# A change to a kernel

A Trainium2 kernel in raw Bass. Each change is traced through the code before it is run; then its result is given, and at the end why.

## The inputs

From the reference program:

~~~python
kernel_name = 'mk_macaron_d2_jaxref_r8_7e9cab'
~~~

The reference program's inputs, by name, type and shape:

~~~text
L0_attn_q: float32 [16, 512, 128]
L0_attn_Wq: float32 [128, 1024]
L0_attn_Wk: float32 [128, 512]
L0_attn_Wv: float32 [128, 512]
L0_attn_Wo: float32 [1024, 128]
L0_ffn_theta: float32 [128, 128]
L0_ffn_phi: float32 [128, 128]
L0_ffn_theta_noise: float32 [128, 128]
L0_ffn_phi_noise: float32 [128, 128]
L1_attn_W_in: float32 [128, 1056]
L1_attn_A_log: float32 [32]
L1_attn_dt_bias: float32 [32]
L1_attn_B_norm_bias: float32 [1, 64]
L1_attn_C_norm_bias: float32 [1, 64]
L1_attn_W_out: float32 [256, 128]
L1_ffn_gate_w: float32 [8, 128]
L1_ffn_gate_b: float32 [8]
L1_ffn_expert_w: float32 [8, 128, 128]
L1_ffn_expert_b: float32 [8, 128]
~~~

## The kernel

This version passes the check below. Parts that the changes do not touch are left out, as marked.

~~~python
from contextlib import ExitStack
import numpy as np
import concourse.bass as bass
from concourse import mybir
F32 = mybir.dt.float32
F16 = mybir.dt.float16
U32 = mybir.dt.uint32
ALU = mybir.AluOpType
ACT = mybir.ActivationFunctionType
AX = mybir.AxisListType.X
P = 128
BATCH, SEQ, D = 16, 512, 128
NT = SEQ // P
HEADS, KVD, DH = 16, 512, 32
NG = 4
EXPERTS, TOPK = 8, 2
# ... lines 17 to 22 left out
        th = (np.float32(1.0) / np.power(np.float32(1250), np.arange(0, dim, 2, dtype=np.float32) / np.float32(dim))).astype(np.float32)
# ... lines 24 to 43 left out
def attention_phase(nc, q_in, x3_out, w, cnt_acc):
    with ExitStack() as ctx:
        def sb(name, shape, dt=F32):
            return ctx.enter_context(nc.sbuf_tensor(name, shape, dt))
# ... lines 48 to 51 left out
        stats = sb("stats", [P, 8, 6])
        mv = sb("mv", [P, 8, 2])
        veps = sb("veps", [P, 8])
        rstd = sb("rstd", [P, 8])
        xn = sb("xn", [P, 8, D])
# ... lines 57 to 76 left out
        gl = sb("gl", [P, NT, EXPERTS])
# ... lines 78 to 81 left out
        ps = ctx.enter_context(nc.psum_tensor("ps", [P, 8, 512], F32))
# ... lines 83 to 85 left out
        S = {n: ctx.enter_context(nc.semaphore("a_" + n)) for n in names}
# ... lines 87 to 96 left out
        AT = {"stats1": 0, "aggr1": 2, "xn1": 5, "turn1": 8, "evac1": 9, "ffn": 11, "squares": 13,
              "ffn_b": 15, "squares_b": 17, "sqrt": 20, "resid": 22, "stats2": 24, "aggr2": 26,
              "xn2": 29, "turn2": 32, "evac2": 33, "gate": 34, "gate_in": 35, "gate_top": 36, "gate_count": 37}
# ... lines 100 to 103 left out
        def iteration(i, par, new, mid, att, old, prefetch):
# ... lines 105 to 113 left out
            with nc.Block(no_gpsimd_drain=True) as block:
# ... lines 115 to 148 left out
                    def mark(ins):
                        done[0] += 1
                        ins.then_inc(S["dve"], 1)
                        return done[0]
# ... lines 153 to 161 left out
                    def normalise(src, lap, part):
                        if part == 0:
                            dve.wait_ge(S["rstd"], lap)
                            if lap == 2:
                                dve.wait_ge(S["xT"], 1)
                        for t in tiles[3 * part:3 * part + 3]:
                            ins = v.tensor_scalar(xn[:, t, :], src(t), mv[:, t, 0:1], rstd[:, t:t + 1],
                                                  ALU.subtract, ALU.mult)
                            if t == tiles[-1]:
                                ins.then_inc(S["xn"], 1)
# ... lines 172 to 345 left out
                def _(pe):
                    mm = nc.tensor.matmul
                    def transposes(lap):
                        pe.wait_ge(S["xn"], lap)
                        if lap == 2:
                            pe.wait_ge(S["sq"], nt // 2)
                        for hf in halves:
                            for t in range(NT):
                                ins = nc.tensor.transpose(ps[:, 4 + hf, P * t:P * t + P], xn[:, NT * hf + t, :],
                                                          w["ident"][:, :])
                        ins.then_inc(S["xT"], 1)
                    def ffn(k):
# ... lines 358 to 365 left out
                    def gate():
# ... lines 367 to 371 left out
                    def project(p, c):
                        kq, g = p // NG, p % NG
                        if c == 0:
                            if p == 0:
                                pe.wait_ge(S["xnT"], 2)
                                if old:
                                    pe.wait_ge(S["gate_read"], 1)
                            else:
                                pe.wait_ge(S["pair_free"], p)
                        wt = w["wq"][:, g, c, :] if kq == 0 else w["wk"][:, c, P * g:P * g + P]
                        mm(ps[:, 4 + c, :], wt, xnTn[:, par], start=True, stop=True).then_inc(S["pair"], 1)
# ... lines 383 to 393 left out
                    def scores(s, t):
# ... lines 395 to 408 left out
                    def values(s):
                        j, kt = s // NT, s % NT
                        pe.wait_ge(S["exp"], NG * (s + 1))
                        if kt == 0 and j:
                            pe.wait_ge(S["den"], j)
                        for g in range(NG):
                            h = NG * g + j
                            mm(ps[DH * g:DH * g + DH, 6, :], vt[:, kt, DH * h:DH * h + DH], pr[:, s % 2, g, :],
                               start=kt == 0, stop=kt == NT - 1, skip_group_check=True)
# ... lines 418 to 486 left out
        def roles(i):
            return dict(new=i < BATCH, mid=1 <= i <= BATCH, att=2 <= i <= BATCH + 1, old=3 <= i, prefetch=i < BATCH - 1)
# ... lines 489 to 511 left out
def layout_p1(x):
    wk = np.asarray(x["L0_attn_Wk"])
    wo = np.asarray(x["L0_attn_Wo"]).reshape(NG, NG, DH, 2, D)
# ... lines 515 to 526 left out
    sb = lambda name, shape, dt=F32: ctx.enter_context(nc.sbuf_tensor(name, shape, dt))
# ... lines 528 to 555 left out
                v.tensor_tensor(w["wo"][:, :, :], wo2[:, :, 0, :], wo2[:, :, 1, :], ALU.add)
# ... lines 557 to 566 left out
N_STATE, R, HP, M_HEADS = 64, 2, 8, 32
D_INNER = M_HEADS * HP
BLK = 32
RMS_EPS = 1e-6
# ... lines 571 to 574 left out
def decay_sums():
    j, m = np.arange(P)[:, None], np.arange(P)[None, :]
    mid = BLK * (m // BLK) + BLK // 2 - 1
    sums = [((j > m) & (j <= mid)) * 1.0 - ((j > mid) & (j <= m)) * 1.0]
# ... lines 579 to 592 left out
def layout_p2(x):
    w = np.asarray(x["L1_attn_W_in"])
    z, xr, rest, th = w[:, :256], w[:, 256:768], w[:, 768:1024], w[:, 1024:]
# ... lines 596 to 606 left out
    sb = lambda name, shape: ctx.enter_context(nc.sbuf_tensor(name, shape, F32))
    w = {"w_in": sb("w_in", [P, 1056]), "w_out": sb("w_out", [P, 2, D]), "a_log": sb("a_log", [P, NT, M_HEADS]),
         "dt_bias": sb("dt_bias", [P, NT, M_HEADS]), "bc_bias": sb("bc_bias", [P, 3, N_STATE]),
         "ew": sb("ew", [P, EXPERTS, D]), "eb": sb("eb", [P, EXPERTS]), "sums": sb("sums", [P, 8, P]),
         "moves": sb("moves", [P, 4, P]), "masks": sb("masks", [P, 2, P]),
         "ident": sb("ident1", [P, P]), "gwT": sb("gwT1", [P, EXPERTS]),
         "gate_b": sb("gate_b1", [P, NT, EXPERTS]), "iota": sb("iota1", [P, NT, EXPERTS])}
# ... lines 614 to 637 left out
def expert_weights(nc, tag, w, cnt_acc, ew):
    with ExitStack() as tmp:
# ... lines 640 to 642 left out
        with nc.Block(no_gpsimd_drain=True) as block:
# ... lines 644 to 647 left out
            def _(dve):
# ... lines 649 to 654 left out
                wait(v.tensor_reduce(share[:, :], pc[:, :].rearrange("p (a e) -> p e a", e=EXPERTS), AX, ALU.add))
                wait(v.tensor_scalar(share[:, :], share[:, :], 0.5 / (BATCH * SEQ * TOPK), None, ALU.mult))
                v.tensor_tensor(ew["w"][:, :, :], w["ew"][:, :, :],
                                share[:, :].rearrange("p (e o) -> p e o", o=1).to_broadcast([P, EXPERTS, D]), ALU.mult)
                wait(v.tensor_tensor(ew["posb"][:, :], w["eb"][:, :], share[:, :], ALU.mult))
                v.tensor_reduce(ew["sumb_all"][:, :], ew["posb"][:, :], AX, ALU.add)
                v.tensor_reduce(ew["sumb"][:, :], ew["posb"][:, 0:EXPERTS:2], AX, ALU.add)
                wait(v.tensor_scalar(ew["negb"][:, :], ew["posb"][:, :], -1.0, None, ALU.mult))
# ... lines 663 to 678 stand in the diff
        dt_raw, lam_raw = bcdl[:, :, 3 * N_STATE:3 * N_STATE + M_HEADS], bcdl[:, :, 256 - M_HEADS:256]
        t_dt, dt = sb("t_dt", [P, NT, M_HEADS]), sb("dt", [P, NT, M_HEADS])
        lam, gam, bet = sb("lam", [P, NT, M_HEADS]), sb("gam", [P, NT, M_HEADS]), sb("bet", [P, NT, M_HEADS])
        wgt, lda, md = sb("wgt", [P, NT, M_HEADS]), sb("lda", [P, NT, M_HEADS]), sb("md", [P, NT])
# ... lines 683 to 691 left out
        bt = sb("bt", [P, 2, NT, 2, P])
        gs, gt = (sb(n, [P, 2, NT, R, P]) for n in ("gs", "gt"))
        gdp, gd = sb("gdp", [P, NT, R, N_STATE]), sb("gd", [P, 2, NT, R])
        zero = sb("zero", [BLK, BLK])
# ... lines 696 to 722 stand in the diff
                def _(sp):
                    if prefetch:
# ... lines 725 to 734 stand in the diff
                @block.vector
                def _(dve):
                    v, done = nc.vector, [0]
                    def mark(ins):
                        done[0] += 1
                        ins.then_inc(S["dve"], 1)
                        return done[0]
                    def wait(ins):
                        dve.wait_ge(S["dve"], mark(ins))
                    def statistics(src, k, var):
                        for t in range(NT):
                            n = mark(v.bn_stats(stats[:, k, t, :], src[:, t, :]))
                        dve.wait_ge(S["dve"], n)
                        for t in range(NT):
                            n = mark(v.bn_aggr(mv[:, k, t, :], stats[:, k, t, :]))
                        dve.wait_ge(S["dve"], n)
                        v.tensor_scalar(veps[:, k, :], mv[:, k, :, 1], LN_EPS, None, ALU.add).then_inc(var, 1)
                    def normalise(src, k, xn_ready):
                        for t in range(NT):
                            ins = v.tensor_scalar(xn[:, k, t, :], src[:, t, :], mv[:, k, t, 0:1], rstd[:, k, t:t + 1],
                                                  ALU.subtract, ALU.mult)
                        ins.then_inc(xn_ready, 1)
                    def expert(e):
# ... lines 758 to 767 left out
                    def shift_dt():
                        dve.wait_ge(S["ev_z"], NT)
# ... lines 770 to 775 left out
                    def steps():
                        dve.wait_ge(S["soft"], 1)
# ... lines 778 to 781 left out
                        wait(v.tensor_scalar(md[:, :], md[:, :], -1.0 / M_HEADS, None, ALU.mult))
                        dve.wait_ge(S["ev_th"], 1)
# ... lines 784 to 788 left out
                    def angles():
# ... lines 790 to 809 left out
                    def rotate():
# ... lines 811 to 819 left out
                        v.tensor_copy(br[:, pp, :, 3, :], br[:, pp, :, 2, :]).then_inc(S["br"], 1)
                    def diagonal():
                        wait(v.tensor_tensor(gdp[:, :, :, :], br[:, pp, :, 0:2, :], br[:, pp, :, 2:3, :].to_broadcast(
                            [P, NT, 2, N_STATE]), ALU.mult))
                        mark(v.tensor_reduce(gd[:, pp], gdp[:, :, :, :], AX, ALU.add))
                    def mask_scores():
                        dve.wait_ge(S["g_ps"], 1)
                        dve.wait_ge(S["gt"], 2)
                        for r in range(R):
                            v.tensor_tensor(gs[:, pp, :, r, :], ps[:, 3 + r, :].rearrange("p (a m) -> p a m", a=4),
                                            w["masks"][:, 0:1, :].to_broadcast([P, 4, P]), ALU.mult).then_inc(S["gs"], 1)
                    def variants(t):
                        if t >= 2:
                            dve.wait_ge(S["ymm"], t - 1)
                        for c in (MID, REF1, REF1 + 1):
                            ins = v.tensor_tensor(xv[:, t % 2, c].rearrange("p h r q -> p h (r q)"),
                                                  xr[:, par, t].rearrange("p h r q -> p h (r q)"),
                                                  coef[:, par, c, t, :].rearrange("p (h o) -> p h o", o=1).to_broadcast(
                                                      [P, M_HEADS, R * HP]), ALU.mult)
                        ins.then_inc(S["xv_v"], 1)
# ... lines 840 to 844 left out
                    def read_outputs(t):
                        pt = part[:, t % 2]
# ... lines 847 to 862 left out
                    def sum_outputs(t):
                        pt = part[:, t % 2]
                        dve.wait_ge(S["y_read"], t + 1)
                        wait(v.tensor_tensor(pt[:, 1], pt[:, 0], pt[:, 1], ALU.add))
                        if t:
                            wait(v.tensor_tensor(pt[:, 1], pt[:, 1], pt[:, 2], ALU.add))
                        dve.wait_ge(S["xv_p"], t + 1)
# ... lines 870 to 921 stand in the diff
                                v.tensor_tensor(y[:, :, :], x[:, :, :], ps[:, 2, :].rearrange(
# ... lines 923 to 945 stand in the diff
                    a = nc.scalar
                    def evacuate(t):
                        act.wait_ge(S["pr_x"], t + 1)
                        a.activation(xr[:, pp, t].rearrange("p h r q -> p (h r q)"), ps[:, 3, :],
                                     ACT.Silu).then_inc(S["ev_x"], 1)
                        act.wait_ge(S["pr_z"], t + 1)
                        a.activation(zs[:, pp, t, :], ps[:, 4, 0:256], ACT.Silu)
                        a.copy(bcdl[:, t, :], ps[:, 4, 256:512]).then_inc(S["ev_z"], 1)
                    def turn(lap):
                        act.wait_ge(S["xT"], lap)
                        if lap == 2 and prep:
# ... lines 957 to 998 stand in the diff
                                a.activation(dec[:, pp, 8], mid[:, 1], ACT.Exp, scale=-1.0)
# ... lines 1000 to 1016 stand in the diff
                                        "p (a m) -> p a m", a=4)).then_inc(S["gt"], 1)
                @block.gpsimd
                def _(pool):
# ... lines 1020 to 1022 left out
                        ins.then_inc(S["pool"], 1)
                        pool.wait_ge(S["pool"], done[0])
                    def rsqrt(dst, src, n, ready):
# ... lines 1026 to 1034 stand in the diff
                                    pool.wait_ge(S["yz"], t - 1)
                                for c in (REF1 + 2, REF_END, 5):
                                    if c == REF_END and t == NT - 1:
                                        continue
                                    ins = g.tensor_tensor(
                                        xv[:, t % 2, c].rearrange("p h r q -> p h (r q)"),
                                        xr[:, par, t].rearrange("p h r q -> p h (r q)"),
# ... lines 1042 to 1074 stand in the diff
                                    wait(g.tensor_tensor(rp[:, 2 + c], bcn[:, :, :, s0:s0 + half],
                                                         sc[:, k].rearrange("p t (o n) -> p t o n", o=1).to_broadcast(
                                                             [P, NT, 3, half]), ALU.mult))
                                g.tensor_tensor(br[:, pp, :, 0:3, half:], rp[:, 2], rp[:, 3], ALU.add).then_inc(S["rp_p"], 1)
                @block.tensor
                def _(pe):
                    mm = nc.tensor.matmul
                    def transposes(src, bank, ready):
# ... lines 1083 to 1096 stand in the diff
                            pe.wait_ge(S["ev_x"], t)
# ... lines 1098 to 1105 stand in the diff
                        mm(ps[:, 5, 128:256], w["moves"][:, 0, :], th[:, :, :], start=True, stop=False, skip_group_check=True)
                        for s in range(1, NT):
                            mm(ps[:, 5, 128 + 32 * s:256], w["moves"][:, 1, :], th[:, 0:NT - s, :], start=False,
                               stop=s == NT - 1, skip_group_check=True)
# ... lines 1110 to 1114 left out
                        mm(ps[:, 5, 256:352], w["moves"][:, 3, :], bet[:, 1:NT, :], start=False, stop=True,
                           skip_group_check=True).then_inc(S["prep_ps"], 1)
# ... lines 1117 to 1126 left out
                    def bc_scores():
                        pe.wait_ge(S["bt"], 1)
# ... lines 1129 to 1134 left out
                    def chunk(t):
# ... lines 1136 to 1155 left out
                        if t < NT - 1:
                            for r in range(R):
                                ins = mm(ps[0:N_STATE, 7, 256:512], br[:, par, t, r, :], xv[:, t % 2, REF_END, :, r, :],
# ... lines 1159 to 1223 stand in the diff
        with nc.Block(no_gpsimd_drain=True) as block:
            @block.vector
            def _(dve):
                nc.vector.memset(zero[:, :], 0.0)
            @block.sync
            def _(sp):
                sp.dma_start(x[:, :, :], x_in[0].rearrange("(t p) d -> p t d", p=P)).then_inc(S["x_in"], 16)
                sp.wait_ge(S["x_in"], 16)
# ... lines 1232 to 1244 stand in the diff
    with ExitStack() as ctx:
        def sb(name, shape, dt=F32):
            return ctx.enter_context(nc.sbuf_tensor("f_" + name, shape, dt))
        x, y = sb("x", [P, GROUP, NT, D]), sb("y", [P, GROUP, NT, D])
        stats, mv = sb("stats", [P, 2, NT, 6]), sb("mv", [P, 2, NT, 2])
        veps, rstd = sb("veps", [P, 2, NT]), sb("rstd", [P, 2, NT])
        xn, xnT = sb("xn", [P, 2, NT, D]), sb("xnT", [P, 2, SEQ])
        acc = sb("acc", [P, 2, SEQ])
        ps = ctx.enter_context(nc.psum_tensor("f_ps", [P, 8, 512], F32))
        names = ("x_in", "x_out", "dve", "var", "rstd", "xn", "xT", "xnT", "ex", "ex_read", "sum", "y")
        S = {n: ctx.enter_context(nc.semaphore("f_" + n)) for n in names}
        nums = sorted(s.num for s in S.values())
        assert nums[-1] - nums[0] + 1 == len(nums)
        def group(i, prefetch):
            with nc.Block(no_gpsimd_drain=True) as block:
                @block.sync
                def _(sp):
                    for u in range(GROUP):
                        sp.wait_ge(S["y"], u + 1)
                        sp.dma_start(x_out[bass.ds(i * GROUP + u, 1)].rearrange("b (t p) d -> p (b t) d", p=P),
                                     y[:, u]).then_inc(S["x_out"], 16)
# ... lines 1266 to 1268 left out
                    sp.wait_ge(S["x_out"], 16 * GROUP)
# ... lines 1270 to 1272 left out
                def _(dve):
                    v, done = nc.vector, [0]
                    def mark(ins):
                        done[0] += 1
                        ins.then_inc(S["dve"], 1)
                        return done[0]
                    def statistics(u):
                        if u >= 2:
                            dve.wait_ge(S["xn"], u - 1)
                        for t in range(NT):
                            n = mark(v.bn_stats(stats[:, u % 2, t, :], x[:, u, t, :]))
                        dve.wait_ge(S["dve"], n)
                        for t in range(NT):
                            n = mark(v.bn_aggr(mv[:, u % 2, t, :], stats[:, u % 2, t, :]))
                        dve.wait_ge(S["dve"], n)
                        v.tensor_scalar(veps[:, u % 2, :], mv[:, u % 2, :, 1], LN_EPS, None, ALU.add).then_inc(S["var"], 1)
                    def residual(u):
                        dve.wait_ge(S["sum"], u + 1)
# ... lines 1291 to 1335 left out
                def _(pe):
                    def turn(u):
# ... lines 1338 to 1385 left out
        sb = lambda name, shape: ctx.enter_context(nc.sbuf_tensor(name, shape, F32))
# ... lines 1387 to 1413 left out
~~~

## The check

Each version is built for the chip and then run in the instruction-level simulator with its race detector on. The run must end, and the outputs must be finite and agree with the reference within bounds. A version can fail by a data race, a semaphore race, a deadlock, NaN or inf, wrong values, a read of memory that it has not written, or a refusal by the build. The simulator fills memory that was never written with NaN and refuses most reads of bytes that still belong to an earlier tile.

## Change 1, to the kernel above

~~~diff
--- before.py
+++ after.py
@@ -663,16 +663,23 @@
                 v.memset(cnt_acc[:, :], 0.0)
         nc.gpsimd.sem_clear(range(min(counted.num, vd.num), max(counted.num, vd.num) + 1))
         nc.all_engine_barrier(sem_only=True)
+MIXER_AT = {
+    "turn_yz": (0, 1), "wo": 2, "out": 3, "xn_gate": 6, "turn_gate": 7, "gate": 9, "top": 11,
+    "variants": (0, 4, 10, 16), "chunks": (3, 9, 15, 21), "outputs": (6, 12, 18, 24),
+    "stats": 0, "xn": 2, "turn": 3, "experts": (4, 6, 8, 10, 12, 14, 16, 18), "sum": 20, "y": 21, "xn2": 23, "turn2": 24,
+    "project": (1, 2, 4, 6), "shift": 7, "soft": 8, "keep": 9, "rates": 11, "steps": 12, "sums": 13, "angles": 14,
+    "weights": 16, "rotate": 17, "bt": 19, "scores": 20,
+}
 def mixer_phase(nc, x_in, x_out, w, ew, cnt_acc):
     with ExitStack() as ctx:
         def sb(name, shape, dt=F32):
             return ctx.enter_context(nc.sbuf_tensor("m_" + name, shape, dt))
-        x, y = sb("x", [P, NT, D]), sb("y", [P, NT, D])
+        x, y, y2 = (sb(n, [P, NT, D]) for n in ("x", "y", "y2"))
         ykeep = sb("ykeep", [P, 2, NT, D])
         stats, mv = sb("stats", [P, 2, NT, 6]), sb("mv", [P, 2, NT, 2])
         veps, rstd = sb("veps", [P, 2, NT]), sb("rstd", [P, 2, NT])
         xn, xnT = sb("xn", [P, 2, NT, D]), sb("xnT", [P, 3, SEQ])
-        acc, rl = sb("acc", [P, 2, SEQ]), sb("rl", [P, 2, SEQ])
+        acc, rl = sb("acc", [P, 2, SEQ]), sb("rl", [P, EXPERTS // 2, SEQ])
         xr, zs = sb("xr", [P, 2, NT, M_HEADS, R, HP]), sb("zs", [P, 2, NT, D_INNER])
         bcdl, th = sb("bcdl", [P, NT, 256]), sb("th", [P, NT, M_HEADS])
         bc = bcdl[:, :, 0:3 * N_STATE].rearrange("p t (c n) -> p t c n", c=3)
@@ -696,27 +703,24 @@
         xv = sb("xv", [P, 2, 6, M_HEADS, R, HP])
         state = sb("state", [N_STATE, M_HEADS, HP])
         part = sb("part", [P, 2, 4, M_HEADS, HP])
-        yz, yy = sb("yz", [P, NT, D_INNER]), sb("yy", [P, D_INNER])
-        rms, yzT = sb("rms", [P, 2, NT]), sb("yzT", [P, NT, 2, P])
+        yz, yy = sb("yz", [P, 2, NT, D_INNER]), sb("yy", [P, D_INNER])
+        ms, rms, yzT = sb("ms", [P, NT]), sb("rms", [P, 2, NT]), sb("yzT", [P, NT, 2, P])
         gl, g8 = sb("gl", [P, NT, EXPERTS]), sb("g8", [P, NT, 8])
         gix, gif = sb("gix", [P, NT, 8], U32), sb("gif", [P, NT, TOPK])
         onehot = sb("onehot", [P, NT, TOPK, EXPERTS])
         ps = ctx.enter_context(nc.psum_tensor("m_ps", [P, 8, 512], F32))
         names = ("x_in", "x_out", "dve", "pool", "act", "var", "rstd", "xn", "xT", "xnT", "ex", "relu", "ex_v",
-                 "rl_used", "sum", "y", "kept", "pr_x", "pr_z", "ev_x", "ev_z", "ev_th", "u", "soft", "dtl",
+                 "added", "sum", "y", "kept", "pr_x", "pr_z", "ev_x", "ev_z", "ev_th", "u", "soft", "dtl",
                  "beta", "prep_ps", "sq", "ms_bc", "bcn", "ang", "sin", "mid", "wgt", "dec", "rp_p", "br",
                  "bt_ps", "bt", "g_ps", "gs", "gt", "xv_v", "xv_p", "ymm", "y_read", "st_mm", "state", "yz",
-                 "ms", "rms", "yzT_ps", "yzT", "wo", "y2", "var2", "rstd2", "xn2", "xT2", "xnT2", "gate",
+                 "ms", "rms", "yzT_ps", "yzT", "th_ps", "wo", "y2", "var2", "rstd2", "xn2", "xT2", "xnT2", "gate",
                  "gate_read")
         S = {n: ctx.enter_context(nc.semaphore("m_" + n)) for n in names}
         nums = sorted(s.num for s in S.values())
         assert nums[-1] - nums[0] + 1 == len(nums)
-        FFN = {"stats": 0, "xn": 1, "turn": 1, "experts": 2, "sum": 10, "y": 10, "xn2": 12, "turn2": 12}
-        PREP = {"project": 0, "shift": 4, "soft": 5, "steps": 6, "sums": 7, "angles": 8, "decays": 9,
-                "rotate": 11, "bt": 13, "scores": 14}
-        SCAN = {"turn": 13, "out": 14, "stats": 15, "xn": 16, "turn2": 17, "gate": 18, "top": 19}
-        SLOTS = 21
-        def iteration(i, par, ffn, prep, scan, prefetch):
+        AT = MIXER_AT
+        SLOTS = 1 + max(max(a) if isinstance(a, tuple) else a for a in AT.values())
+        def iteration(i, par, ffn, prep, scan, tail, prefetch):
             pp = 1 - par
             with nc.Block(no_gpsimd_drain=True) as block:
                 @block.sync
@@ -725,10 +729,10 @@
                         sp.wait_ge(S["y"], 1)
                         sp.dma_start(x[:, :, :], x_in[bass.ds(i + 1, 1)].rearrange(
                             "b (t p) d -> p (b t) d", p=P)).then_inc(S["x_in"], 16)
-                    if scan:
+                    if tail:
                         sp.wait_ge(S["y2"], NT)
-                        sp.dma_start(x_out[bass.ds(i - 2, 1)].rearrange("b (t p) d -> p (b t) d", p=P),
-                                     ykeep[:, par]).then_inc(S["x_out"], 16)
+                        sp.dma_start(x_out[bass.ds(i - 3, 1)].rearrange("b (t p) d -> p (b t) d", p=P),
+                                     y2[:, :, :]).then_inc(S["x_out"], 16)
                         sp.wait_ge(S["x_out"], 16)
                     if prefetch:
                         sp.wait_ge(S["x_in"], 16)
@@ -870,52 +874,51 @@
                         for r in range(R):
                             wait(v.scalar_tensor_tensor(pt[:, r], xv[:, t % 2, 5, :, r, :], gd[:, par, t, r:r + 1],
                                                         pt[:, 1 - r], ALU.mult, ALU.add))
-                        v.tensor_tensor(yz[:, t, :], pt[:, 1].rearrange("p h q -> p (h q)"), zs[:, par, t, :],
+                        v.tensor_tensor(yz[:, par, t, :], pt[:, 1].rearrange("p h q -> p (h q)"), zs[:, par, t, :],
                                         ALU.mult).then_inc(S["yz"], 1)
                         dve.wait_ge(S["yz"], t + 1)
-                        n = mark(v.tensor_tensor_reduce(yy[:, :], yz[:, t, :], yz[:, t, :], 1.0, 0.0,
-                                                        ALU.mult, ALU.add, rms[:, 0, t:t + 1]))
+                        n = mark(v.tensor_tensor_reduce(yy[:, :], yz[:, par, t, :], yz[:, par, t, :], 1.0, 0.0,
+                                                        ALU.mult, ALU.add, ms[:, t:t + 1]))
                         if t == NT - 1:
                             dve.wait_ge(S["dve"], n)
-                            v.tensor_scalar(rms[:, 0, :], rms[:, 0, :], 1.0 / D_INNER, RMS_EPS, ALU.mult,
+                            v.tensor_scalar(ms[:, :], ms[:, :], 1.0 / D_INNER, RMS_EPS, ALU.mult,
                                             ALU.add).then_inc(S["ms"], 1)
                     for q in range(SLOTS):
-                        if scan:
-                            if q % 3 == 0 and q < 3 * NT:
-                                variants(q // 3)
-                            if q % 3 == 2 and q < 3 * NT:
-                                read_outputs(q // 3)
-                                sum_outputs(q // 3)
-                            if q == SCAN["out"]:
+                        if tail:
+                            if q == AT["out"]:
                                 dve.wait_ge(S["wo"], 1)
-                                dve.wait_ge(S["rms"], 1)
                                 for t in range(NT):
-                                    v.scalar_tensor_tensor(ykeep[:, par, t, :], ps[:, 6, P * t:P * t + P],
-                                                           rms[:, 1, t:t + 1], ykeep[:, par, t, :],
+                                    v.scalar_tensor_tensor(y2[:, t, :], ps[:, 5, P * t:P * t + P],
+                                                           rms[:, pp, t:t + 1], ykeep[:, pp, t, :],
                                                            ALU.mult, ALU.add).then_inc(S["y2"], 1)
-                            if q == SCAN["stats"]:
                                 dve.wait_ge(S["y2"], NT)
-                                statistics(ykeep[:, par], 1, S["var2"])
-                            if q == SCAN["xn"]:
+                                statistics(y2, 1, S["var2"])
+                            if q == AT["xn_gate"]:
                                 dve.wait_ge(S["rstd2"], 1)
-                                normalise(ykeep[:, par], 1, S["xn2"])
-                            if q == SCAN["gate"]:
+                                normalise(y2, 1, S["xn2"])
+                            if q == AT["gate"]:
                                 dve.wait_ge(S["gate"], 1)
-                                v.tensor_tensor(gl[:, :, :], ps[:, 6, 0:NT * EXPERTS].rearrange(
+                                v.tensor_tensor(gl[:, :, :], ps[:, 5, 0:NT * EXPERTS].rearrange(
                                     "p (t e) -> p t e", t=NT), w["gate_b"][:, :, :], ALU.add).then_inc(S["gate_read"], 1)
-                            if q == SCAN["top"]:
+                            if q == AT["top"]:
                                 dve.wait_ge(S["gate_read"], 1)
                                 top_two(v, dve, S["dve"], mark, gl, g8, gix, gif)
                                 count_choices(v, dve, S["dve"], mark, gif, onehot, w, cnt_acc)
+                        if scan:
+                            if q in AT["variants"]:
+                                variants(AT["variants"].index(q))
+                            if q in AT["outputs"]:
+                                read_outputs(AT["outputs"].index(q))
+                                sum_outputs(AT["outputs"].index(q))
                         if ffn:
-                            if q == FFN["stats"]:
+                            if q == AT["stats"]:
                                 statistics(x, 0, S["var"])
-                            if q == FFN["xn"]:
+                            if q == AT["xn"]:
                                 dve.wait_ge(S["rstd"], 1)
                                 normalise(x, 0, S["xn"])
-                            if 0 <= q - FFN["experts"] < EXPERTS and (q - FFN["experts"]) % 2 == 0:
-                                expert(q - FFN["experts"])
-                            if q == FFN["y"]:
+                            if q in AT["experts"] and AT["experts"].index(q) % 2 == 0:
+                                expert(AT["experts"].index(q))
+                            if q == AT["y"]:
                                 dve.wait_ge(S["sum"], 1)
                                 if prep:
                                     dve.wait_ge(S["kept"], 1)
@@ -923,23 +926,23 @@
                                     "p (t d) -> p t d", t=NT), ALU.add).then_inc(S["y"], 1)
                                 dve.wait_ge(S["y"], 1)
                                 statistics(y, 0, S["var"])
-                            if q == FFN["xn2"]:
+                            if q == AT["xn2"]:
                                 dve.wait_ge(S["rstd"], 2)
                                 normalise(y, 0, S["xn"])
                         if prep:
-                            if q == PREP["shift"]:
+                            if q == AT["shift"]:
                                 shift_dt()
-                            if q == PREP["steps"]:
+                            if q == AT["steps"]:
                                 steps()
-                            if q == PREP["angles"]:
+                            if q == AT["angles"]:
                                 angles()
-                            if q == PREP["decays"]:
+                            if q == AT["weights"]:
                                 source_weights()
-                            if q == PREP["rotate"]:
+                            if q == AT["rotate"]:
                                 rotate()
-                            if q == PREP["bt"]:
+                            if q == AT["bt"]:
                                 diagonal()
-                            if q == PREP["scores"]:
+                            if q == AT["scores"]:
                                 mask_scores()
                 @block.scalar
                 def _(act):
@@ -957,42 +960,42 @@
                             act.wait_ge(S["ev_z"], NT)
                         a.copy(xnT[:, lap - 1, :], ps[:, 2, :]).then_inc(S["xnT"], 1)
                     for q in range(SLOTS):
-                        if scan:
-                            if q == SCAN["turn"]:
-                                act.wait_ge(S["yzT_ps"], 1)
-                                a.copy(yzT[:, 0:2], ps[:, 6, :].rearrange("p (t c m) -> p t c m", t=2, c=2))
-                                a.copy(yzT[:, 2:4], ps[:, 7, :].rearrange("p (t c m) -> p t c m", t=2,
-                                                                          c=2)).then_inc(S["yzT"], 1)
-                            if q == SCAN["turn2"]:
+                        if tail:
+                            if q in AT["turn_yz"]:
+                                k = AT["turn_yz"].index(q)
+                                act.wait_ge(S["yzT_ps"], k + 1)
+                                a.copy(yzT[:, 2 * k:2 * k + 2], ps[:, 5, :].rearrange(
+                                    "p (t c m) -> p t c m", t=2, c=2)).then_inc(S["yzT"], 1)
+                            if q == AT["turn_gate"]:
                                 act.wait_ge(S["xT2"], 1)
-                                a.copy(xnT[:, 2, :], ps[:, 7, :]).then_inc(S["xnT2"], 1)
+                                a.copy(xnT[:, 2, :], ps[:, 5, :]).then_inc(S["xnT2"], 1)
                         if ffn:
-                            if q == FFN["turn"]:
+                            if q == AT["turn"]:
                                 turn(1)
-                            if 0 <= q - FFN["experts"] < EXPERTS and (q - FFN["experts"]) % 2:
-                                e = q - FFN["experts"]
+                            if q in AT["experts"] and AT["experts"].index(q) % 2:
+                                e = AT["experts"].index(q)
                                 act.wait_ge(S["ex"], e + 1)
-                                if e >= 4:
-                                    act.wait_ge(S["rl_used"], e // 2 - 1)
-                                a.activation(rl[:, e // 2 % 2, :], ps[:, 1, :], ACT.Relu,
+                                a.activation(rl[:, e // 2, :], ps[:, 1, :], ACT.Relu,
                                              bias=ew["posb"][:, e:e + 1]).then_inc(S["relu"], 1)
-                            if q == FFN["turn2"]:
+                            if q == AT["turn2"]:
                                 turn(2)
                         if prep:
-                            if 0 <= q - PREP["project"] < NT:
-                                evacuate(q - PREP["project"])
-                            if q == PREP["shift"]:
-                                a.copy(th[:, :, :], ps[:, 5, 0:NT * M_HEADS].rearrange(
-                                    "p (t h) -> p t h", t=NT)).then_inc(S["ev_th"], 1)
+                            if q in AT["project"]:
+                                evacuate(AT["project"].index(q))
+                            if q == AT["shift"]:
                                 act.wait_ge(S["ev_z"], NT)
                                 a.activation(sqb[:, :, :, :], bc, ACT.Square).then_inc(S["sq"], 1)
-                            if q == PREP["soft"]:
+                            if q == AT["soft"]:
                                 a.activation(lam[:, :, :], lam_raw, ACT.Exp, scale=-1.0)
                                 act.wait_ge(S["u"], 1)
                                 a.activation(dt[:, :, :], t_dt[:, :, :], ACT.Exp).then_inc(S["act"], 1)
                                 act.wait_ge(S["act"], 1)
                                 a.activation(dt[:, :, :], dt[:, :, :], ACT.Ln, bias=1.0).then_inc(S["soft"], 1)
-                            if q == PREP["decays"] - 1:
+                            if q == AT["rates"]:
+                                act.wait_ge(S["th_ps"], 1)
+                                a.copy(th[:, :, :], ps[:, 5, 0:NT * M_HEADS].rearrange(
+                                    "p (t h) -> p t h", t=NT)).then_inc(S["ev_th"], 1)
+                            if q == AT["angles"]:
                                 act.wait_ge(S["prep_ps"], 1)
                                 act.wait_ge(S["mid"], 1)
                                 a.activation(dec[:, pp, 0], mid[:, 0], ACT.Exp)
@@ -1000,17 +1003,16 @@
                                 a.activation(dec[:, pp, 1:4].rearrange("p c t h -> p (c t h)"), ps[:, 3, 128:512], ACT.Exp)
                                 a.activation(dec[:, pp, 4:8].rearrange("p c t h -> p (c t h)"), ps[:, 4, :],
                                              ACT.Exp).then_inc(S["dec"], 1)
-                            if q == PREP["rotate"] - 1:
                                 act.wait_ge(S["ang"], 1)
                                 a.activation(sc[:, :].rearrange("p c t h -> p (c t h)"),
                                              ang[:, :].rearrange("p c t h -> p (c t h)"), ACT.Sin).then_inc(S["sin"], 1)
-                            if q == PREP["bt"]:
+                            if q == AT["bt"]:
                                 act.wait_ge(S["bt_ps"], 1)
                                 for k in range(2):
                                     ins = a.copy(bt[:, pp, 2 * k:2 * k + 2], ps[:, 3 + k, :].rearrange(
                                         "p (t c m) -> p t c m", t=2, c=2))
                                 ins.then_inc(S["bt"], 1)
-                            if q == PREP["scores"]:
+                            if q == AT["scores"]:
                                 act.wait_ge(S["g_ps"], 1)
                                 for r in range(R):
                                     a.copy(gt[:, pp, :, r, :], ps[:, 3 + r, :].rearrange(
@@ -1026,9 +1028,13 @@
                         g.tensor_tensor(dst, src, w["minus_half"][:, 0:n], ALU.pow).then_inc(ready, 1)
                     half = N_STATE // 2
                     for q in range(SLOTS):
+                        if tail:
+                            if q == AT["out"]:
+                                pool.wait_ge(S["var2"], 1)
+                                rsqrt(rstd[:, 1, :], veps[:, 1, :], NT, S["rstd2"])
                         if scan:
-                            if q % 3 == 0 and q < 3 * NT:
-                                t = q // 3
+                            if q in AT["variants"]:
+                                t = AT["variants"].index(q)
                                 if t >= 2:
                                     pool.wait_ge(S["ymm"], t - 1)
                                     pool.wait_ge(S["st_mm"], t - 1)
@@ -1042,33 +1048,39 @@
                                         coef[:, par, c, t, :].rearrange("p (h o) -> p h o", o=1).to_broadcast(
                                             [P, M_HEADS, R * HP]), ALU.mult)
                                 ins.then_inc(S["xv_p"], 1)
-                            if q == 3 * NT - 1:
+                            if q == AT["outputs"][-1]:
                                 pool.wait_ge(S["ms"], 1)
-                                rsqrt(rms[:, 1, :], rms[:, 0, :], NT, S["rms"])
-                            if q == SCAN["stats"]:
-                                pool.wait_ge(S["var2"], 1)
-                                rsqrt(rstd[:, 1, :], veps[:, 1, :], NT, S["rstd2"])
+                                rsqrt(rms[:, par, :], ms[:, :], NT, S["rms"])
                         if ffn:
-                            if q == FFN["stats"]:
+                            if q == AT["stats"]:
                                 pool.wait_ge(S["var"], 1)
                                 rsqrt(rstd[:, 0, :], veps[:, 0, :], NT, S["rstd"])
-                            if q == FFN["y"]:
+                            if q in AT["experts"] and AT["experts"].index(q) % 4 == 3:
+                                n = AT["experts"].index(q) // 2
+                                pool.wait_ge(S["relu"], n + 1)
+                                g.tensor_tensor(rl[:, n - 1, :], rl[:, n - 1, :], rl[:, n, :], ALU.add).then_inc(S["added"], 1)
+                                if n == 3:
+                                    pool.wait_ge(S["added"], 2)
+                                    g.tensor_tensor(rl[:, 0, :], rl[:, 0, :], rl[:, 2, :], ALU.add).then_inc(S["added"], 1)
+                            if q == AT["y"]:
                                 pool.wait_ge(S["var"], 2)
                                 rsqrt(rstd[:, 0, :], veps[:, 0, :], NT, S["rstd"])
                         if prep:
-                            if q == 1:
+                            if q == AT["keep"]:
+                                if tail:
+                                    pool.wait_ge(S["y2"], NT)
                                 g.tensor_copy(ykeep[:, pp], y[:, :, :]).then_inc(S["kept"], 1)
-                            if q == PREP["shift"]:
+                            if q == AT["shift"]:
                                 pool.wait_ge(S["ms_bc"], 1)
                                 wait(g.tensor_tensor(rbc[:, :], rbc[:, :], w["minus_half"][:, 0:NT * 3], ALU.pow))
                                 wait(g.tensor_tensor(bcn[:, :, :, :],
                                                      bc, rbc4, ALU.mult))
-                            if q == PREP["steps"]:
+                            if q == AT["soft"]:
                                 g.tensor_tensor(bcn[:, :, :, :].rearrange("p t c n -> p t (c n)"),
                                                 bcn[:, :, :, :].rearrange("p t c n -> p t (c n)"),
                                                 w["bc_bias"][:, :, :].rearrange("p (o c) n -> p o (c n)", o=1).to_broadcast(
                                                     [P, NT, 3 * N_STATE]), ALU.mult).then_inc(S["bcn"], 1)
-                            if q == PREP["rotate"]:
+                            if q == AT["rotate"]:
                                 pool.wait_ge(S["bcn"], 1)
                                 pool.wait_ge(S["sin"], 1)
                                 for c, (s0, k) in enumerate(((0, 0), (half, 1))):
@@ -1083,14 +1095,6 @@
                         for t in range(NT):
                             ins = nc.tensor.transpose(ps[:, bank, P * t:P * t + P], src[:, t, :], w["ident"][:, :])
                         ins.then_inc(ready, 1)
-                    def add_relu(n):
-                        pe.wait_ge(S["relu"], n + 1)
-                        if n == 0:
-                            pe.wait_ge(S["xnT"], 1)
-                        for t in range(NT):
-                            ins = mm(ps[:, 2, P * t:P * t + P], rl[:, n % 2, P * t:P * t + P], w["ident"][:, :],
-                                     start=n == 0 and t == 0, stop=False, skip_group_check=True)
-                        ins.then_inc(S["rl_used"], 1)
                     def project(t):
                         xs = xnT[:, 1, P * t:P * t + P]
                         if t:
@@ -1098,8 +1102,14 @@
                         mm(ps[:, 3, :], xs, w["w_in"][:, 0:512], start=True, stop=True).then_inc(S["pr_x"], 1)
                         if t:
                             pe.wait_ge(S["ev_z"], t)
-                        mm(ps[:, 5, M_HEADS * t:M_HEADS * t + M_HEADS], xs, w["w_in"][:, 1024:1056], start=True, stop=True)
                         mm(ps[:, 4, :], xs, w["w_in"][:, 512:1024], start=True, stop=True).then_inc(S["pr_z"], 1)
+                    def rates():
+                        if tail:
+                            pe.wait_ge(S["gate_read"], 1)
+                        for t in range(NT):
+                            ins = mm(ps[:, 5, M_HEADS * t:M_HEADS * t + M_HEADS], xnT[:, 1, P * t:P * t + P],
+                                     w["w_in"][:, 1024:1056], start=True, stop=True)
+                        ins.then_inc(S["th_ps"], 1)
                     def sums():
                         pe.wait_ge(S["dtl"], 1)
                         pe.wait_ge(S["ev_z"], NT)
@@ -1159,65 +1169,70 @@
                                          start=r == 0, stop=r == R - 1, skip_group_check=True)
                             ins.then_inc(S["st_mm"], 1)
                     for q in range(SLOTS):
-                        if scan:
-                            if q % 3 == 1 and q < 3 * NT:
-                                chunk(q // 3)
-                            if q == SCAN["turn"] - 1:
-                                pe.wait_ge(S["yz"], NT)
+                        if tail:
+                            if q in AT["turn_yz"]:
+                                k = AT["turn_yz"].index(q)
+                                if k:
+                                    pe.wait_ge(S["yzT"], 1)
+                                for t in range(2):
+                                    for c in range(2):
+                                        o = 256 * t + P * c
+                                        ins = nc.tensor.transpose(ps[:, 5, o:o + P], yz[:, pp, 2 * k + t, P * c:P * c + P],
+                                                                  w["ident"][:, :])
+                                ins.then_inc(S["yzT_ps"], 1)
+                            if q == AT["wo"]:
+                                pe.wait_ge(S["yzT"], 2)
                                 for t in range(NT):
                                     for c in range(2):
-                                        o = 256 * (t % 2) + P * c
-                                        ins = nc.tensor.transpose(ps[:, 6 + t // 2, o:o + P], yz[:, t, P * c:P * c + P],
-                                                                  w["ident"][:, :])
-                                ins.then_inc(S["yzT_ps"], 1)
-                            if q == SCAN["out"]:
-                                pe.wait_ge(S["yzT"], 1)
-                                for t in range(NT):
-                                    for c in range(2):
-                                        ins = mm(ps[:, 6, P * t:P * t + P], yzT[:, t, c, :], w["w_out"][:, c, :],
+                                        ins = mm(ps[:, 5, P * t:P * t + P], yzT[:, t, c, :], w["w_out"][:, c, :],
                                                  start=c == 0, stop=c == 1)
                                 ins.then_inc(S["wo"], 1)
-                            if q == SCAN["turn2"]:
+                            if q == AT["turn_gate"]:
                                 pe.wait_ge(S["xn2"], 1)
-                                transposes(xn[:, 1], 7, S["xT2"])
-                            if q == SCAN["gate"]:
+                                transposes(xn[:, 1], 5, S["xT2"])
+                            if q == AT["gate"]:
                                 pe.wait_ge(S["xnT2"], 1)
-                                pe.wait_ge(S["y2"], NT)
                                 for t in range(NT):
-                                    ins = mm(ps[:, 6, EXPERTS * t:EXPERTS * t + EXPERTS], xnT[:, 2, P * t:P * t + P],
+                                    ins = mm(ps[:, 5, EXPERTS * t:EXPERTS * t + EXPERTS], xnT[:, 2, P * t:P * t + P],
                                              w["gwT"][:, :], start=True, stop=True)
                                 ins.then_inc(S["gate"], 1)
+                        if scan:
+                            if q in AT["chunks"]:
+                                chunk(AT["chunks"].index(q))
                         if ffn:
-                            if q == FFN["turn"]:
+                            if q == AT["turn"]:
                                 pe.wait_ge(S["xn"], 1)
                                 transposes(xn[:, 0], 2, S["xT"])
-                            if 0 <= q - FFN["experts"] < EXPERTS:
-                                e = q - FFN["experts"]
+                            if q in AT["experts"]:
+                                e = AT["experts"].index(q)
                                 if e == 0:
                                     pe.wait_ge(S["xnT"], 1)
                                 if e >= 2:
                                     pe.wait_ge(S["relu" if e % 2 else "ex_v"], e // 2)
                                 mm(ps[:, e % 2, :], ew["w"][:, e, :], xnT[:, 0, :], start=True, stop=True).then_inc(S["ex"], 1)
-                                if e % 2 == 0 and e:
-                                    add_relu(e // 2 - 1)
-                            if q == FFN["sum"]:
-                                add_relu(EXPERTS // 2 - 1)
+                            if q == AT["sum"]:
                                 pe.wait_ge(S["ex_v"], EXPERTS // 2)
                                 for t in range(NT):
-                                    ins = mm(ps[:, 2, P * t:P * t + P], acc[:, 1, P * t:P * t + P], w["ident"][:, :],
+                                    mm(ps[:, 2, P * t:P * t + P], acc[:, 1, P * t:P * t + P], w["ident"][:, :],
+                                       start=t == 0, stop=False, skip_group_check=True)
+                                pe.wait_ge(S["added"], 3)
+                                for t in range(NT):
+                                    ins = mm(ps[:, 2, P * t:P * t + P], rl[:, 0, P * t:P * t + P], w["ident"][:, :],
                                              start=False, stop=True, skip_group_check=True)
                                 ins.then_inc(S["sum"], 1)
-                            if q == FFN["turn2"]:
+                            if q == AT["turn2"]:
                                 pe.wait_ge(S["xn"], 2)
                                 transposes(xn[:, 0], 2, S["xT"])
                         if prep:
-                            if 0 <= q - PREP["project"] < NT:
-                                project(q - PREP["project"])
-                            if q == PREP["sums"]:
+                            if q in AT["project"]:
+                                project(AT["project"].index(q))
+                            if q == AT["rates"]:
+                                rates()
+                            if q == AT["sums"]:
                                 sums()
-                            if q == PREP["bt"]:
+                            if q == AT["bt"]:
                                 turn_bc()
-                            if q == PREP["scores"]:
+                            if q == AT["scores"]:
                                 bc_scores()
             nc.gpsimd.sem_clear(range(nums[0], nums[-1] + 1))
             nc.all_engine_barrier(sem_only=True)
@@ -1232,13 +1247,13 @@
         nc.gpsimd.sem_clear(range(nums[0], nums[-1] + 1))
         nc.all_engine_barrier(sem_only=True)
         def roles(i):
-            return dict(ffn=i < BATCH, prep=1 <= i <= BATCH, scan=2 <= i, prefetch=i < BATCH - 1)
-        for i in range(2):
+            return dict(ffn=i < BATCH, prep=1 <= i <= BATCH, scan=2 <= i <= BATCH + 1, tail=3 <= i, prefetch=i < BATCH - 1)
+        for i in range(3):
             iteration(i, i % 2, **roles(i))
         with nc.Fori(0, (BATCH - 4) // 2, 1) as k:
-            iteration(k * 2 + 2, 0, **roles(2))
             iteration(k * 2 + 3, 1, **roles(3))
-        for i in range(BATCH - 2, BATCH + 2):
+            iteration(k * 2 + 4, 0, **roles(4))
+        for i in range(BATCH - 1, BATCH + 3):
             iteration(i, i % 2, **roles(i))
 def last_ffn_phase(nc, x_in, x_out, w, ew):
     GROUP = 4
~~~

### Trace

1. The hunks in order.
- `MIXER_AT` replaces `FFN`, `PREP` and `SCAN`. New `y2`, `rl` of 4 slots, `yz` with a parity, `ms` apart from `rms`. Semaphore `rl_used` becomes `added`; `th_ps` is new.
- SP stores `y2` to `x_out[i - 3]`.
- DVE splits the old scan end into `tail`, using PSUM bank 5, `rms[:, pp]`, `ykeep[:, pp]` and `y2`.
- ACT turns `yz` in two laps through bank 5; the `th` copy moves to slot 11, and the sine follows the decays in slot 14.
- Pool gets the `rl` adds, `rsqrt` into `rms[:, par]`, and `keep` at slot 9.
- PE loses `add_relu`, gains `rates()`, and rebuilds the sum in bank 2.
- Roles and loop: three leading iterations, a loop from 3, and a drain to 18.

2. Which sample does each stage touch? Sample e has ffn at i=e, prep at e+1, scan at e+2, tail at e+3. For e=0: Pool keeps at i=1 (par 1, pp 0) in `ykeep[:,0]`. Scan at i=2 (par 0) writes `yz[:,0]` and `rms[:,0]`. Tail at i=3 (par 1, pp 0) reads index 0 of all three and stores at `i - 3` = 0. For e=15: keep at 16 (pp 1), scan at 17 (par 1), tail at 18 (pp 1). The indices agree.

3. Is every iteration issued once? `range(3)` gives 0, 1, 2. The loop count is (16-4)//2 = 6, so k=0..5 gives 3..14 with parities 1, 0. The last range gives 15..18. `roles(3)` and `roles(4)` have all four roles and prefetch; 14 < 15 still prefetches. At 18, `scan` stops at 17 and only tail runs. Sixteen tails cover i=3..18.

4. Does keep overwrite a live `ykeep`? At i=3, prep handles sample 2 and writes `ykeep[:,0]`, which the tail reads. The added `pool.wait_ge(S["y2"], NT)` needs all four DVE instructions that read it. DVE reaches them at slot 3 and Pool at slot 9. This closes. The next `y` write at slot 21 waits on `kept`.

5. Bank 5, in tail. PE transposes for k=0; ACT copies and sets `yzT` to 1; PE waits 1 for k=1; ACT sets 2; PE waits 2 and runs `wo`. DVE reads after `wo` and sets `y2` to 4, then statistics, `rstd2`, `xn2`. PE waits `xn2` before `transposes(xn[:, 1], 5, ...)`, so DVE's reads are behind it. ACT reads after `xT2`; PE waits `xnT2` before the gate matmuls; this makes the removed `y2` wait redundant. DVE reads and sets `gate_read`. `rates()` waits it when tail is on. At i=1 and 2 there is no tail, so nothing else holds the bank.

6. Bank 5 between `rates()` and `sums()`. ACT's copy waits `th_ps`, then sets `ev_th`. DVE `steps()` waits `ev_th` and PE waits `dtl` before `sums()`. The line that increments `dtl` is left out. The printed matmul in `sums()` reads `th[:, :, :]`, so the unchanged chain must cover the copy into `th`, and that copy is also the bank 5 read. Its producer keeps the same semaphore, only later.

7. Does `rates()` read `xnT[:, 1]` after it is rewritten? ACT rewrites it in `turn(2)` at slot 24 after `xT` reaches 2, which a PE transpose issued after `rates()` increments. The Trainium skill's TensorE page states that matmuls start and complete in program order. That orders it, and the value is the previous iteration's, as `project` uses.

8. Banks 6 and 7 now belong to `chunk` as far as the printed tail shows; banks 3 and 4 keep project, sums, bt, scores in the same relative order. ACT and DVE readers at "scores" stay apart through `gt` >= 2.

9. The `rl` sum. Odd experts 1, 3, 5, 7 write `rl` slots 0..3. Pool at slot 10 (index 3, n=1) waits `relu` 2, adds slot 1 into slot 0, `added`=1. At slot 18 (index 7, n=3) it waits `relu` 4, adds slot 3 into slot 2, `added`=2, waits 2, adds slot 2 into slot 0, `added`=3. PE waits 3. Pool operands are all SBUF, so the PSUM ban does not matter.

10. The sum in bank 2: who clears it? The first `acc` matmul has `start=t == 0`. By the Trainium skill's PSUM page, that clears the written-bits of the whole bank on the written quadrants. Parts t=1..3 then overwrite, and the `rl` matmuls add. The removed `add_relu` held a wait on `xnT` 1; PE still waits that at expert 0, so ACT's read of bank 2 is finished. DVE reads after `sum`.

11. Could the slots deadlock? Slot 7: ACT waits `xT2`, from `xn2` at DVE slot 6, from Pool `rsqrt` at slot 3, from `var2` at DVE slot 3. Slot 11: ACT waits `th_ps`; PE waits `gate_read` from DVE slot 9. Pool slot 10 waits `ymm` 1, `st_mm` 1 and `yz` 1: chunk 0 is slot 3, outputs 0 slot 6. Pool slot 16 waits count 2: chunk 1 at 9, outputs 1 at 12. PE slot 20 waits `added` 3 from Pool slot 18 and `ex_v` 4 from DVE slot 16. DVE slot 21 waits `sum` and `kept` (Pool 9). DVE slot 24 follows chunk 3 at 21. No printed wait points at a later slot of a blocked engine.

12. Does the merged ACT slot 14 form a cycle? ACT issues `dec` before waiting `ang`, so even a producer of `ang` that needs `dec` is served. `rotate` at 17 and Pool's wait on `sin` come later. `angles()` is left out, but ACT no longer waits for anything ahead of `dec` that it did not wait for earlier.

13. `rms`: DVE's `rms` wait is gone. The reads are of `rms[:, pp]`, written in the previous iteration, while Pool writes `rms[:, par]` after `ms`. The clear and all-engine barrier after each block separate iterations. The same barrier covers `yz`; within a block the tail reads pp and scan writes par.

14. `y2`: DVE writes once per block, SP waits `y2` 4 and then `x_out` 16 before the block ends. First use is at i=3, after its write in the same block.

15. Space grows by 2 KiB for `y2`, 4 for `rl`, 4 for `yz` and 16 bytes for `ms`, about 10 KiB per partition. Several allocations are left out, so the total cannot be formed; the printed large ones are heavy, which leaves some risk. The semaphore list grows by one to 63.

16. The riskiest new access is Pool's copy into `ykeep[:, pp]` beside the tail's read; `pool.wait_ge(S["y2"], NT)` closes it. Bank 5 reuse closes with `gate_read` and `th_ps`. No fault was found, and the forecast is a pass, with SBUF space and the unseen helpers as the remaining doubt.

Verdict before the run: it passes the check (chance of passing: 84 in 100).

### Result

The version failed with a semaphore race.

~~~text
SemaphoreRace: Pool (I-8369) clears semaphore 193:m_rms from 1 to 0 but is not ordered after these increments of it, which may then land after it:
  Pool (I-8199) (incremented it to 1)
~~~

## Trying a fix

The message says that the clear of `m_rms` (I-8369, on Pool) is not ordered after Pool's own increment of it to 1 (I-8199). That increment comes from `rsqrt(rms[:, par, :], ms[:, :], NT, S["rms"])` in slot `AT["outputs"][-1]`, 24, where Pool has no later work. The change removed the only printed wait on it, `dve.wait_ge(S["rms"], 1)`, because DVE now reads the previous iteration's `rms[:, pp]`. Step 13 noted the removal but trusted the clear and barrier; the block is built with `no_gpsimd_drain=True`, so nothing holds the clear until Pool's last instruction completes. A repair can supply a wait for 1 before the clear. Pool is the place: it issues the clear itself, and the wait also puts the `rms` write before the next block's reads. The unwaited `kept` at i=16 precedes Pool work that is waited on.

~~~diff
--- before.py
+++ after.py
@@ -1052,4 +1052,5 @@
                                 pool.wait_ge(S["ms"], 1)
                                 rsqrt(rms[:, par, :], ms[:, :], NT, S["rms"])
+                                pool.wait_ge(S["rms"], 1)
                         if ffn:
                             if q == AT["stats"]:
~~~

Pool reaches its clear only after `m_rms` stands at 1, and the next iteration's DVE reads then follow the write as well. The wait cannot deadlock: its producer is the instruction in front of it, and Pool has nothing later in that block. No count or space changes. The doubt left is the tail, which first runs at i=3 and may hide a second fault in bank 5 or in left-out helpers; a pass is likelier. Chance of passing: 86 in 100.

The patched version passed the check.

The pass confirms that `pool.wait_ge(S["rms"], 1)` ends the reported race, and that neither space nor the tail from i=3 on hid a second fault that the check finds; the patched version was not run on a chip. The patch cures the fault. It gives up no part of the change; Pool only no longer reaches the block's end before its `pow` completes. By the code, a wait on DVE after its last `sum_outputs` would also serve; it was not run.

## Why change 1 failed

A clear must be ordered after every earlier increment of its semaphore, as the message says. Before the change, DVE's wait at `SCAN["out"]`, in the block of the increment, gave that order.

On a chip the order is open too: by the Trainium skill, completion gates a semaphore's waiters (GPSIMD page), and the sequencer waits for dispatch only (PSUM page). The stray count would mislead nobody; the possible harm is the unordered `rms` write, read next iteration; not run.

The trace in hindsight. The forecast was wrong. Step 13 saw the place and closed it wrongly: "DVE's `rms` wait is gone", then "The clear and all-engine barrier after each block separate iterations." It assumed that reaching the clear means that Pool's `pow` has completed. The printed `nc.all_engine_barrier(sem_only=True)` shows no drain of Pool either. Searching the printed new code for `S["rms"]` finds only the increment. The increments of the two new semaphores, `th_ps` and `added`, do have waits: `act.wait_ge(S["th_ps"], 1)` and `pe.wait_ge(S["added"], 3)`. In the patched version `rms` has one as well.

Step 12 is right about `ang`, but its last sentence is false: ahead of `dec` ACT now also waits `S["th_ps"]` in slot 11 and, with tail on, `S["yzT_ps"]` in slots 0 and 1 and `S["xT2"]` in slot 7. Steps 5 and 11 followed these waits, and they are harmless.

To carry over. When a change drops a semaphore's wait, as when its consumer moves into a later block, check that the block's `sem_clear` is still ordered after each increment. A wait for that increment gives the order, and so does a wait for later compute work of the same engine, as for `kept` at i=16. A `sem_only` barrier after a block with `no_gpsimd_drain=True` does not stand in for such a wait when the increment is Pool's.
